# A change to a kernel

A Trainium2 kernel in Tile. Each change is traced through the code before it is run; then its result is given, and at the end why.

## The inputs

From the reference program:

~~~python
kernel_name = 'mk_hybrid_d1_jaxref_r8_484a71'
~~~

The reference program's inputs, by name, type and shape:

~~~text
L0_attn_a_x: float32 [4, 256, 512]
L0_attn_a_w_attn: float32 [1536, 512]
L0_attn_a_w_proj: float32 [512, 512]
L0_attn_a_adapter_wte: float32 [10, 512]
L0_attn_a_gating: float32 [1]
L0_attn_b_in_proj_w: float32 [18560, 512]
L0_attn_b_conv_w: float32 [10240, 1, 4]
L0_attn_b_conv_b: float32 [10240]
L0_attn_b_dt_bias: float32 [128]
L0_attn_b_A_log: float32 [128]
L0_attn_b_D: float32 [128]
L0_attn_b_norm_w: float32 [8192]
L0_attn_b_out_w: float32 [512, 8192]
L0_ffn_weight: float32 [512, 512]
L0_ffn_bias: float32 [512]
L0_ffn_centroids: float32 [64, 512]
L0_ffn_assignments: int32 [512]
~~~

## The kernel

This version passes the check below. Parts that the changes do not touch are left out, as marked.

~~~python
from contextlib import ExitStack
import numpy as np
import concourse.bass as bass
import concourse.tile as tile
from concourse import mybir
from concourse._compat import with_exitstack
F32 = mybir.dt.float32
F32R = mybir.dt.float32r
BF16 = mybir.dt.bfloat16
I32 = mybir.dt.int32
U32 = mybir.dt.uint32
AF = mybir.ActivationFunctionType
ALU = mybir.AluOpType
AX = mybir.AxisListType
PSUM = bass.MemoryType.PSUM
DRAM = bass.MemoryType.DRAM
P = 128
B, L, C = 4, 256, 512
NT = B * L
TT = NT // P
KC = C // P
NH, HD = 32, 16
# ... lines 23 to 27 left out
NCL = 64
FH = (NCL + C) // 2
# ... lines 30 to 32 left out
for _name, _w in (
    ("ident", 128), ("neg", 128), ("rot", 128), ("bdk", 2), ("bdv", 128), ("idx", 1), ("tri", 384),
# ... lines 35 to 38 left out
NCOL_KEEP = COLS["ident"][1]
NCOL_ATTN = COLS["bdv"][1]
def constants():
# ... lines 42 to 45 left out
    put("ident", np.eye(P, dtype=np.float32))
    upper = (r[None, :] >= r[:, None]).astype(np.float32)
    put("tri", np.concatenate([upper, np.ones((P, P), np.float32), upper], 1))
    put("neg", np.where(r[None, :] > r[:, None], -1e30, 0.0).astype(np.float32))
    theta = (
        np.float32(1.0)
        / np.float32(10000.0) ** (np.arange(0, HD, 2, dtype=np.float32) / np.float32(HD))
    ).astype(np.float32)
    angle = np.outer(np.arange(L, dtype=np.float32), theta).astype(np.float32)
# ... lines 55 to 59 left out
    put("bdv", (np.arange(80)[:, None] // NA == r[None, :] // HD).astype(np.float32))
# ... lines 61 to 69 left out
):
    nc = tc.nc
    load = nc.sync.dma_start
    keep = ctx.enter_context(tc.tile_pool(name="keep", bufs=1))
    dram = ctx.enter_context(tc.tile_pool(name="dram", bufs=1, space=DRAM))
    x = keep.tile([P, TT, C], F32, name="x")
    con = keep.tile([P, NCOL_KEEP], F32R, name="con")
    ident = con.bitcast(F32)
# ... lines 78 to 81 left out
    stat = ctx.enter_context(tc.tile_pool(name="stat", bufs=4))
    def split(hl, v, engine=nc.vector):
        nc.scalar.copy(hl[0], v)
        engine.tensor_tensor(hl[1], v, hl[0].bitcast(F32), ALU.subtract)
    def mm3(o, ls, rs, first=True, last=True):
        n = len(ls)
        for k in range(n):
            (lh, ll), (rh, rl) = ls[k], rs[k]
# ... lines 90 to 92 left out
    def warmed(o, vs):
        for v in vs:
            nc.tensor.matmul(o[:, : v.shape[1]], ones, v, start=True, stop=True)
    def primed(func):
        r = stat.tile([P, 6], F32, name="primed", tag="st")[:, 0:1]
        tc.keep_in_program_order(nc.scalar.activation(r, ones[:, 0:1], func))
    class Norm:
        def __init__(self, name):
            self.mv = keep.tile([P, TT, 2], F32, name=f"{name}mv")
            self.rstd = keep.tile([P, TT], F32, name=f"{name}rs")
        def stats(self, t, pin=lambda ins: ins):
            st = stat.tile([P, 6], F32, name="st", tag="st")
            pin(nc.vector.bn_stats(st, x[:, t, :]))
            pin(nc.vector.bn_aggr(self.mv[:, t, :], st))
        def root(self, a, b):
            r = self.rstd[:, a:b]
            ins = nc.scalar.activation(r, self.mv[:, a:b, 1], AF.Sqrt, bias=eps)
            nc.vector.reciprocal(r, r)
            return ins.ins
        def shift(self, a, b):
            nc.vector.scalar_tensor_tensor(
                self.mv[:, a:b, 1], self.mv[:, a:b, 0], -1.0, self.rstd[:, a:b], ALU.mult, ALU.mult
            )
        def scale_there(self, t, xn):
            nc.scalar.activation(
                xn, x[:, t, :], AF.Identity, bias=self.mv[:, t, 1:2], scale=self.rstd[:, t : t + 1]
            )
        def scale(self, t, xn):
            nc.vector.tensor_scalar(
                xn, x[:, t, :], self.mv[:, t, 0:1], self.rstd[:, t : t + 1],
                ALU.subtract, ALU.mult,
            )
        def turn(self, xn, tr, xs):
            for k in range(KC):
                nc.tensor.transpose(tr[:, k, :], xn[:, k * P : (k + 1) * P], ident)
            split(xs, tr)
        def turned(self, t, xn, tr, xs):
            self.scale(t, xn)
            self.turn(xn, tr, xs)
    class Feed:
        def __init__(self, name, w1, p2):
            self.norm = Norm(name)
            self.name, self.p2 = name, p2
            t = lambda n, s, d=F32: w1.tile(s, d, name=f"{name}{n}")
            self.bias = t("b", [P, C])
            load(self.bias, ffb.to_broadcast([P, C]))
            idx = t("i", [NCL, 1])
            load(idx, cst[:NCL, COLS["idx"][0] : COLS["idx"][1]])
            asg_i = t("a", [NCL, C], I32)
            load(asg_i, asg.to_broadcast([NCL, C]))
# ... lines 143 to 145 left out
            for k in range(KC):
                r = p2.tile([P, 2, FH], F32, name=f"{name}r", tag="fr")
                load(r, ffw[:, k])
# ... lines 149 to 152 left out
        def tile(self, t, xs, halves):
            p2 = self.p2
            pa, pb = halves
            for j, o in enumerate(halves):
                mm3(o, [[v[:, k, :] for v in xs] for k in range(KC)],
                    [[v[:, k, j, :] for v in self.w] for k in range(KC)])
            small = lambda n, w: p2.tile([P, w], F32, name=f"{self.name}{n}", tag=f"f{n}")
            nm = small("nm", 1)
            nc.vector.tensor_reduce(nm, pa[:, :NCL], AX.X, ALU.max, negate=True)
            nc.vector.tensor_scalar(nm, nm, 10.0, None, ALU.mult)
            e, se = small("e", NCL), small("se", 1)
            nc.scalar.activation(e, pa[:, :NCL], AF.Exp, bias=nm, scale=10.0, accum_out=se)
            nc.vector.reciprocal(se, se)
            hit, sel = small("hit", NCL), small("sel", 1)
            nc.vector.tensor_scalar(hit, e, se, 0.01, ALU.mult, ALU.is_gt)
            nc.vector.tensor_reduce(sel, hit, AX.X, ALU.max)
            nc.vector.tensor_tensor(self.hits, self.hits, hit, ALU.max)
            new = self.new[:, t, :]
            m = FH - NCL
            nc.vector.tensor_tensor(new[:, :m], pa[:, NCL:], self.bias[:, :m], ALU.add)
            nc.vector.tensor_tensor(new[:, m:], pb, self.bias[:, m:], ALU.add)
            nc.vector.scalar_tensor_tensor(new, new, sel, x[:, t, :], ALU.mult, ALU.add)
        def select(self, cnt, rows):
            nc.tensor.matmul(cnt, self.hits, ones, start=True, stop=True)
            csel = self.p2.tile([NCL, P], BF16, name=f"{self.name}c", tag="fc")
            nc.vector.tensor_scalar(csel, cnt, 0.5, None, ALU.is_gt)
            nc.tensor.matmul(rows, csel, self.onehot, start=True, stop=True)
            self.mask = rows.bitcast(U32)
        def take(self, t, pin=lambda ins: ins):
            pin(nc.vector.copy_predicated(x[:, t, :], self.mask, self.new[:, t, :]))
    def attention(later):
        with ExitStack() as es:
            inner = ExitStack()
            pool = lambda name, bufs, **kw: es.enter_context(tc.tile_pool(name=name, bufs=bufs, **kw))
            w1 = pool("a_w", 1)
# ... lines 188 to 196 stand in the diff
            rot = col("rot").rearrange("p (c f s d) -> p c f s d", c=2, f=2, s=2)
            identb = w1.tile([P, P], BF16, name="identb")
            negb = w1.tile([P, P], BF16, name="negb")
            gate_s = w1.tile([P, 1], F32, name="gate_s")
            wp_s = [w1.tile([P, KC, C], F32R, name=f"wp{j}") for j in range(2)]
            norm = Norm("a")
            def weights(w, src, tag, engine):
                for k in range(0, KC, 2):
                    r = p2.tile([P, 2, C], F32, name="ar", tag=tag)
                    load(r, src[:, k : k + 2, :])
                    for j in range(2):
                        split([v[:, k + j, :] for v in w], r[:, j, :], engine)
            def normed(norm, t):
                xn = p1.tile([P, C], F32, name="axn", tag="axn")
                tr = ps.tile([P, KC, P], F32, name="tr", tag="m")
                xs = [p2.tile([P, KC, P], F32R, name=f"axs{j}", tag=f"axs{j}") for j in range(2)]
                norm.turned(t, xn, tr, xs)
                return xs
            def projected(xs, w, where):
                pq = where[0].tile([P, C], F32, name="pq", tag=where[1])
                mm3(pq, [[v[:, k, :] for v in xs] for k in range(KC)],
                    [[v[:, k, :] for v in w] for k in range(KC)])
                return pq
            def rotated(pq, c, f, name):
                pv = pq.rearrange("p (h d) -> p h d", h=NH)
                cos, sin = (
                    rot[:, c, f, s, :].unsqueeze(1).to_broadcast([P, NH, HD]) for s in range(2)
                )
                t1 = p2.tile([P, NH, HD], F32, name="t1", tag="t1")
                nc.vector.tensor_tensor(t1, pv, cos, ALU.mult)
                t2 = p1.tile([P, NH, HD], F32, name="t2", tag="t2")
                hd = HD // 2
                nc.vector.tensor_tensor(t2[:, :, :hd], pv[:, :, hd:], sin[:, :, :hd], ALU.mult)
                nc.vector.tensor_tensor(t2[:, :, hd:], pv[:, :, :hd], sin[:, :, hd:], ALU.mult)
                r = p2.tile([P, NH, HD], F32, name=name, tag=name)
                nc.gpsimd.tensor_tensor(r, t1, t2, ALU.add)
                return r
            NS = 2
            stacks = [[w1.tile([P, 8, 4, HD], F32R, name=f"st{f}{i}") for i in range(NS)] for f in range(2)]
            for f in range(2):
                for v in stacks[f]:
                    nc.gpsimd.memset(v.bitcast(F32), 0.0)
# ... lines 239 to 247 stand in the diff
                    st[:n, :, LO[f], :], src, st[:n, :, 0, :].bitcast(F32), ALU.subtract
                )
                return st.rearrange("p h s d -> p (h s d)")
            wte_s = p1.tile([P, 2, C], F32, name="wte_s", tag="ya")
            wte_s = wte_s.rearrange("p c f -> p (c f)")[:, : KC * 80].rearrange("p (k a) -> p k a", k=KC)
            wt = [p1.tile([P, KC, 80], F32R, name=f"wt{j}") for j in range(2)]
            AW = 8 * NA
            akbd = w1.tile([P, 17 * AW], F32R, name="akbd")
            nc.gpsimd.memset(akbd.bitcast(F32), 0.0)
            def adapter_weights():
                pk = ps.tile([80, C], F32, name="pk", tag="m")
                mm3(pk, [[v[:, k, :] for v in wt] for k in range(KC)],
                    [[v[:, k, :] for v in wk_s] for k in range(KC)])
                ak = p2.tile([80, NH, HD], F32, name="ak", tag="t1")
                bdk = col("bdk")[:20].unsqueeze(1).unsqueeze(3).to_broadcast([20, NH // 2, 2, HD])
                nc.vector.tensor_tensor(
                    ak[:20].rearrange("p (b e) d -> p b e d", e=2),
# ... lines 265 to 271 stand in the diff
                    o = akbd[:, 4 * q * AW : (4 * q + 5) * AW].rearrange("p (j w) -> p j w", j=4)
                    nc.scalar.copy(o[:, :, : 2 * NA], tr)
            avbd = w1.tile([80, 4, P], F32, name="avbd")
            def adapter_values():
                pv = ps.tile([80, C], F32, name="pv", tag="m")
                mm3(pv, [[v[:, k, :] for v in wt] for k in range(KC)],
                    [[v[:, k, :] for v in wv_s] for k in range(KC)])
                nc.vector.tensor_tensor(
                    avbd,
                    pv.rearrange("p (s c) -> p s c", s=4),
# ... lines 282 to 290 stand in the diff
                xs = []
                for c in range(2):
                    xs.append(normed(norm, 2 * b + c))
                    yield
                    for f, w in ((0, wq_s), (1, wk_s)):
# ... lines 296 to 302 stand in the diff
                for f in range(2):
                    o = p2.tile([P, 4, L], F32R, name=f"pc{f}", tag=f"pc{f}")
                    for c in range(2):
                        s = stacked(qk[b, c, f][:, q * 8 : q * 8 + 8, :], f)
                        tr = ps.tile([P, 4, P], F32R, name="trp", tag="m")
                        for j in range(4):
                            nc.tensor.transpose(tr[:, j, :], s[:, j * P : (j + 1) * P], con)
                        cs = slice(c * P, (c + 1) * P)
                        nc.scalar.copy(o[:, :, cs], tr) if f else nc.vector.tensor_copy(o[:, :, cs], tr)
                    out.append(o)
                turned_[b, q] = out
            def adapter_scores(b, q):
                pa = ps.tile([AW, L], F32, name="pa", tag="m")
                for j in range(4):
                    n = (4 * q + j) * AW
                    nc.tensor.matmul(
                        pa, akbd[:, n : n + AW], turned_[b, q][0][:, j, :], start=(j == 0), stop=(j == 3)
                    )
                sa = p1.tile([AW, 4, P], F32, name="sa", tag="paT").rearrange("p s i -> p (s i)")[:, :L]
                nc.scalar.copy(sa, pa)
                tr = ps.tile([P, 2, AW], F32, name="tra", tag="m")
                for c in range(2):
                    nc.tensor.transpose(tr[:, c, :], sa[:, c * P : (c + 1) * P], ident[:AW, :AW])
                nc.scalar.copy(
# ... lines 327 to 410 stand in the diff
                sc = st["as"].rearrange("p c h a -> p (c h) a")
                wide = lambda v: v.unsqueeze(2).to_broadcast([P, 2 * NH, NA])
                nm = p1.tile([P, 2 * NH], F32, name="anm")
                nc.vector.tensor_reduce(nm, sc, AX.X, ALU.max, negate=True)
                nc.gpsimd.tensor_tensor(sc, sc, wide(nm), ALU.add)
                nc.scalar.activation(sc, sc, AF.Exp, scale=float(4.0 / np.sqrt(np.float32(C))))
                sa = p1.tile([P, 2 * NH], F32, name="asum")
                nc.vector.tensor_reduce(sa, sc, AX.X, ALU.add)
                nc.vector.reciprocal(sa, sa)
                nc.vector.tensor_scalar(sa, sa, gate_s, None, ALU.mult)
                nc.gpsimd.tensor_tensor(sc, sc, wide(sa), ALU.mult)
                yield
                for c in range(2):
                    pt = ps.tile([80, 4, P], F32, name="pt", tag="m")
                    for s in range(4):
                        h = c * NH + s * 8
                        nc.tensor.transpose(
                            pt[:, s, :], sc[:, h : h + 8, :].rearrange("p h a -> p (h a)"), ident
                        )
                    paT = p1.tile([80, 4, P], F32, name="paT", tag="paT")
                    nc.scalar.copy(paT, pt)
                    pa = ps.tile([P, C], F32, name="pya", tag="m")
# ... lines 433 to 437 left out
                    nc.scalar.copy(st["ya"][:, c, :], pa)
                    yield
            def closed(b, k):
                st = state[b]
                y = st["y"][:, :, k * P : (k + 1) * P]
                nc.vector.tensor_tensor(y, y, st["ya"][:, :, k * P : (k + 1) * P], ALU.add)
                tr = ps.tile([P, L], F32, name="try2", tag="m")
                for c in range(2):
                    nc.tensor.transpose(tr[:, c * P : (c + 1) * P], y[:, c, :], ident)
                split([v[:, k, :] for v in st["yT"]], tr)
            def ended(b):
                st = state.pop(b)
                pos = []
                for c in range(2):
                    pos.append(ps.tile([P, C], F32, name="po", tag="m"))
                    cs = slice(c * P, (c + 1) * P)
                    mm3(pos[c], [[v[:, k, cs] for v in st["yT"]] for k in range(KC)],
                        [[v[:, k, :] for v in wp_s] for k in range(KC)])
                for c, po in enumerate(pos):
                    t = 2 * b + c
                    ins = nc.vector.tensor_tensor(x[:, t, :], x[:, t, :], po, ALU.add)
                    if t == TT - 1:
                        tc.keep_in_program_order(ins)
                    if feed is None:
                        continue
                    feed.norm.stats(t)
                    feed.norm.root(t, t + 1)
                    if b < B - 1:
                        slow.append(fed(feed, t))
                    else:
                        late[t] = p2.tile([P, C], F32, name="axn", tag="t1")
                        feed.norm.scale(t, late[t])
                for t, xn in late.items():
                    tr = ps.tile([P, KC, P], F32, name="tr", tag="m")
                    xs = [p2.tile([P, KC, P], F32R, name=f"axs{j}", tag=f"axs{j}") for j in range(2)]
                    feed.norm.turn(xn, tr, xs)
                    late[t] = xs
            def fed(f, t):
                xs = normed(f.norm, t)
                yield
                f.tile(t, xs, [ps.tile([P, FH], F32, name="pd", tag="m") for _ in range(2)])
                yield
            xv = x_in.rearrange("(t p) c -> p t c", p=P)
            load(x[:, 0, :], xv[:, 0, :])
            load(x[:, 1, :], xv[:, 1, :])
            cs = p2.tile([P, NH, HD], F32, name="cs", tag="t1").rearrange("p h d -> p (h d)")
            load(cs[:, :P], cst[:, :NCOL_KEEP])
            nc.vector.tensor_copy(con, cs[:, :P])
            warmed(ps.tile([P, C], F32, name="warm", tag="m"), [ones] * 10)
            wpool = inner.enter_context(tc.tile_pool(name="a_p", bufs=1))
            wq_s, wk_s, wv_s = (
# ... lines 489 to 493 left out
            weights(wq_s, wq, "pc0", nc.vector)
            load(acon, cst[:, NCOL_KEEP:NCOL_ATTN])
            weights(wk_s, wk, "pc1", nc.vector)
            weights(wv_s, wv, "pc0", nc.gpsimd)
            load(x[:, 2:TT, :], xv[:, 2:TT, :])
            load(gate_s, gating.to_broadcast([P, 1]))
            load(wte_s, wte)
            nc.gpsimd.tensor_copy(identb, ident)
            nc.gpsimd.tensor_copy(negb, col("neg"))
            for _ in prepared(0):
                pass
            for t in range(2, TT):
                norm.stats(t)
            norm.root(2, TT)
            weights(wp_s, wproj, "pc1", nc.gpsimd)
            jobs, slow = [], []
            def adapter():
                split(wt, wte_s)
                adapter_weights()
                adapter_scores(0, 0)
# ... lines 514 to 555 stand in the diff
                        for v in (1, 2)
                    ))
                    for t in range(4):
# ... lines 559 to 570 stand in the diff
            for t, xs in late.items():
                feed.tile(t, xs, [ps_s.tile([P, FH], F32, name="pd", tag="sc") for _ in range(2)])
            return feed
    def mixer(feed, later):
        with ExitStack() as es, ExitStack() as inner:
            pool = lambda name, bufs, **kw: es.enter_context(tc.tile_pool(name=name, bufs=bufs, **kw))
            inside = lambda name, bufs, **kw: inner.enter_context(tc.tile_pool(name=name, bufs=bufs, **kw))
            freed = {"reuse_waits": "tile"}
            w0 = pool("m0", 1, **freed)
            po_ = pool("mo", 2, **freed)
            ps = pool("m_m", 2, space=PSUM, **freed)
            w1 = inside("m1", 1, **freed)
            pw = inside("mw", 3, **freed)
            es_y, es_p = ExitStack(), ExitStack()
            ps_y = es_y.enter_context(tc.tile_pool(name="m_y", bufs=1, space=PSUM, side="right", **freed))
            ps_p = es_p.enter_context(tc.tile_pool(name="m_p", bufs=2, space=PSUM, **freed))
            NW = win.shape[0]
            raws, pieces = {}, {}
            xs = [w1.tile([P, KC, NT], F32R, name=f"mx{i}") for i in range(2)]
            def fetch(i):
                if i < NW and i not in raws:
                    raws[i] = pw.tile([P, KC, P], F32, name="wr", tag="wr", bufs=3)
                    load(raws[i], win[i])
            def prepare(i):
                for n in range(i, i + 3):
                    fetch(n)
                if i < NW and i not in pieces:
                    pieces[i] = [pw.tile([P, KC, P], F32R, name=f"w{j}", tag=f"w{j}") for j in range(2)]
                    split(pieces[i], raws.pop(i), nc.gpsimd if i < 5 else nc.vector)
            def project(w, pp, cols):
                mm3(pp[:, cols], [[v[:, k, :] for v in w] for k in range(KC)],
                    [[v[:, k, cols] for v in xs] for k in range(KC)])
            wdt_s = pw.tile([P, KC, P], F32, name="wdt_s", tag="wr", bufs=3)
            load(wdt_s, wdt)
            wd = [pw.tile([P, KC, P], F32R, name=f"wd{i}", tag=f"w{i}") for i in range(2)]
            split(wd, wdt_s, nc.gpsimd)
            tri = w1.tile([P, 3 * P], F32, name="tri")
            load(tri, cst[:, COLS["tri"][0] : COLS["tri"][1]])
            dtb_s = w1.tile([P, 1], F32, name="dtb_s")
            load(dtb_s, dtb)
            a_s = w1.tile([P, 1], F32, name="a_s")
            load(a_s, alog)
            nc.scalar.activation(a_s, a_s, AF.Exp)
            nc.vector.tensor_scalar(a_s, a_s, -1.0, None, ALU.mult)
            prepare(0)
            prepare(1)
            cw_s = w1.tile([P, NB + 2 * G, 4], F32, name="cw_s")
            load(cw_s, cw)
            cb_s = w1.tile([P, NB + 2 * G], F32, name="cb_s")
            load(cb_s, cb)
            nw_s = w0.tile([P, NB], F32, name="nw_s")
            load(nw_s, nw)
            dh = w1.tile([P, NB], F32, name="dh")
            load(dh, dskip)
            mnorm = Norm("m")
            feed.select(
                ps.tile([NCL, P], F32, name="cnt", tag="m"),
                ps_y.tile([P, B * L], F32, name="msk", tag="pyy")[:, :C],
            )
            first = [ps_p.tile([P, NT], F32, name="pp", tag="pp") for _ in range(2)]
            xns = {}
            def normalised(p):
                quarter = lambda j, n: project((wd, pieces[0])[j], first[j], slice(n * L, (n + 1) * L))
                if p > 0:
                    quarter(0, p - 1)
                if p < B:
                    for t in (2 * p, 2 * p + 1):
                        tr = ps.tile([P, KC, P], F32, name="tr", tag="m")
                        mnorm.turn(xns.pop(t), tr, [v[:, :, t * P : (t + 1) * P] for v in xs])
                if p > 0:
                    quarter(1, p - 1)
            for p in range(B):
                pin = {"pin": tc.keep_in_program_order} if p else {}
                ts = (2 * p, 2 * p + 1)
                if p == 0:
# ... lines 646 to 649 left out
                    for t in ts:
# ... lines 651 to 654 left out
                        warmed(ps.tile([P, C], F32, name="warm", tag="m"), [x[:, t, :]])
# ... lines 656 to 667 left out
            normalised(B - 1)
            normalised(B)
            later.close()
            p2 = inside("m2", 2, **freed)
            cumd = dram.tile([H, NT], F32, name="cumd")
            col_t = w1.tile([P, H, B, 3], F32, name="col_t")
            dt_t = w1.tile([P, TT, H], F32, name="dt_t")
            pp = first[0]
            reset = p2.tile([P, NT], F32, name="reset", tag="sq")[:, :512]
            nc.gpsimd.memset(reset, 1.0)
            nc.gpsimd.memset(reset.rearrange("p (c i) -> p c i", i=P)[:, :, 0:1], 0.0)
            hs = [slice(half * 512, half * 512 + 512) for half in range(2)]
# ... lines 680 to 682 left out
            vs, es2, lgs, ss = dtile("dv", 0), dtile("de", 0), dtile("dl", 1), dtile("dsr", 1)
            for v, e, h in zip(vs, es2, hs):
                nc.scalar.activation(v, pp[:, h], AF.Identity, bias=dtb_s)
                nc.vector.scalar_tensor_tensor(e, v, -1.0, v, ALU.mult, ALU.min)
            for e in es2:
                nc.scalar.activation(e, e, AF.Exp)
            for e, lg in zip(es2, lgs):
                nc.scalar.activation(lg, e, AF.Ln, bias=ones[:, 0:1])
            for s, e in zip(ss, es2):
                nc.vector.tensor_scalar(s, e, 1.0 / 3.0, -0.5, ALU.mult, ALU.add)
                nc.vector.tensor_tensor(s, s, e, ALU.mult)
                nc.vector.scalar_tensor_tensor(s, s, 1.0, e, ALU.add, ALU.mult)
            dts, das, cums = dtile("ddt", 0), dtile("dda", 1), dtile("dcum", 0)
            for s, e, lg, v, dt, da, cum, h in zip(ss, es2, lgs, vs, dts, das, cums, hs):
# ... lines 697 to 700 left out
                nc.vector.tensor_scalar(da, dt, 0.0, a_s, ALU.max, ALU.mult)
                nc.vector.tensor_tensor_scan(cum, reset, da, 0.0, ALU.mult, ALU.add)
                load(cumd[:, h], cum)
            for half in range(2):
                cum, dt = cums[half], dts[half]
                qs = slice(half * 4, half * 4 + 4)
                bs = slice(half * 2, half * 2 + 2)
# ... lines 708 to 710 left out
                nc.vector.tensor_tensor(
                    suf, fst[:, :, P - 1 : P].to_broadcast([P, 2, P]), fst, ALU.subtract
                )
                tr = ps.tile([P, 4, P], F32, name="trd", tag="m")
                for q in range(4):
                    nc.tensor.transpose(tr[:, q, :], cum[:, q * P : (q + 1) * P], ident)
                tv = tr.rearrange("p (b c) h -> p b c h", b=2)
                for c in range(2):
                    nc.scalar.activation(
                        col_t[:, :, bs, c].rearrange("p h b -> p b h"), tv[:, :, c, :],
                        AF.Copy, scale=(-1.0, 1.0)[c],
                    )
                tr = ps.tile([P, 2, P], F32, name="trs", tag="m")
                for q in range(2):
                    nc.tensor.transpose(tr[:, q, :], suf[:, q, :], ident)
                nc.scalar.copy(col_t[:, :, bs, 2].rearrange("p h b -> p b h"), tr)
                tr = ps.tile([P, 4, P], F32, name="trd", tag="m")
                for q in range(4):
                    nc.tensor.transpose(tr[:, q, :], dt[:, q * P : (q + 1) * P], ident)
                nc.scalar.activation(dt_t[:, qs, :], tr, AF.Relu)
            silus = []
            def conv(pp, ch, tag, bufs):
# ... lines 733 to 736 left out
                av = acc.rearrange("p (b t) -> p b t", b=B)
# ... lines 738 to 746 left out
            def scores(bt, ct):
                gm = p2.tile([P, B, 3, P], F32, name="gm", tag="gm")
                for b in range(B):
                    pg = ps.tile([P, 3, P], F32, name="pg", tag="m")
                    k0, k1 = bt[:, b * L : b * L + P], bt[:, b * L + P : (b + 1) * L]
                    q1 = ct[:, b * L + P : (b + 1) * L]
                    nc.tensor.matmul(
                        pg[:, 0:2, :].rearrange("p s i -> p (s i)"), k0, ct[:, b * L : (b + 1) * L],
                        start=True, stop=True,
                    )
                    nc.tensor.matmul(pg[:, 2, :], k1, q1, start=True, stop=True)
                    nc.vector.tensor_tensor(gm[:, b], pg, tri.rearrange("p (s i) -> p s i", s=3), ALU.mult)
                return gm
            def rows(h):
# ... lines 761 to 763 left out
            def differences(h, r):
# ... lines 765 to 771 left out
                nc.gpsimd.affine_select(
                    rv[:, :, 0, :], rv[:, :, 0, :], pattern=[[0, B], [1, P]],
                    compare_op=ALU.is_ge, fill=-1e30, base=0, channel_multiplier=-1,
# ... lines 775 to 783 left out
            def turned(n, x2):
                xd = p2.tile([P, TT, P], F32, name="xd", tag="xd", bufs=1)
                for half in range(2):
                    yield xd
                    hs = slice(half * 4, half * 4 + 4)
                    tr = ps.tile([P, 4, P], F32, name="trx", tag="m")
# ... lines 790 to 799 left out
            def product(xd, es2):
                py = ps_y.tile([P, B, L], F32, name="pyy", tag="pyy")
# ... lines 802 to 875 left out
            at = {v: i for i, v in enumerate(order)}
            def projected(kind, n):
                i = at[kind, n]
                prepare(i + 1)
                prepare(i + 2)
                w = pieces.pop(i)
                if i == 0:
                    return first[1]
                pp = (
                    ps_y.tile([P, NT], F32, name="pp", tag="pyy") if (kind, n) == ("g", 0)
                    else ps_p.tile([P, NT], F32, name="pp", tag="pp")
                )
                for half in range(2):
                    project(w, pp, slice(half * 512, half * 512 + 512))
                return pp
# ... lines 891 to 897 left out
            for i in range(NB + 1):
# ... lines 899 to 901 left out
                if 1 <= i <= NB:
                    m = i - 1
                    px2, gt, xd, em = stage.pop(m)
                    py = product(xd, em)
# ... lines 906 to 965 left out
            turned_ = {}
            def fed(t):
                where = (ps_o, "po") if t == TT - 1 else (ps_d, "pd")
                feed.tile(
                    t, turned_.pop(t), [where[0].tile([P, FH], F32, name="pd", tag=where[1]) for _ in range(2)]
                )
            for t in range(TT):
# ... lines 973 to 983 left out
                tr = ps.tile([P, KC, P], F32, name="tr", tag="m")
                turned_[t] = [f2.tile([P, KC, P], F32R, name=f"gxs{j}", tag=f"gxs{j}", bufs=3) for j in range(2)]
# ... lines 986 to 1053 left out
~~~

## The check

Each version is built for the chip and then run in the instruction-level simulator with its race detector on. The run must end, and the outputs must be finite and agree with the reference within bounds. A version can fail by a data race, a semaphore race, a deadlock, NaN or inf, wrong values, a read of memory that it has not written, or a refusal by the build. The simulator fills memory that was never written with NaN and refuses most reads of bytes that still belong to an earlier tile. Tile gives a tile its slot at its first write; tiles of one tag take their slots in the order in which the code first writes them, while other ready work may be reordered; a deadlock over slots is found when the kernel is built. The race detector takes semaphore waits and drains, with what follows from them, as order. Queue order serves between TensorE's matmuls and transposes, except in the row-tile case below; on another engine it does not order a compute instruction's write after an earlier compute instruction's read, whatever the distance. It also counts as data races, when nothing orders them, two engines on one PSUM bank and 32-partition quadrant, reads included; two matmuls from different row tiles of one tiling mode into one bank and quadrant; and two Pool instructions in which different Q7 cores both read or both write the same 16 partitions, the cores being counted from each operand's start partition. A wait on an engine's compute instruction covers its earlier compute instructions. Most reads of SBUF or PSUM bytes last written under another tensor's name are refused, padding included.

## Change 1, to the kernel above

~~~diff
--- before.py
+++ after.py
@@ -188,9 +188,8 @@
             p1 = pool("a1", 1)
             p2 = pool("a2", 2)
             p3 = pool("a3", 3)
-            ps = pool("a_m", 2, space=PSUM)
-            ps_s = pool("a_s", 3, space=PSUM)
-            ps_t = pool("a_t", 2, space=PSUM)
+            ps = pool("a_m", 3, space=PSUM)
+            ps_s = pool("a_s", 4, space=PSUM)
             ps_y = pool("a_y", 1, space=PSUM)
             acon = w1.tile([P, NCOL_ATTN - NCOL_KEEP], F32, name="acon")
             col = lambda name: acon[:, COLS[name][0] - NCOL_KEEP : COLS[name][1] - NCOL_KEEP]
@@ -239,9 +238,10 @@
             turn_at = [0, 0]
             HI = (slice(0, 2), slice(0, 3, 2))
             LO = (2, 1)
-            def stacked(src, f, n=P):
-                st = stacks[f][turn_at[f] % NS]
-                turn_at[f] += 1
+            def stacked(src, f, n=P, of=None):
+                of = f if of is None else of
+                st = stacks[of][turn_at[of] % NS]
+                turn_at[of] += 1
                 v = src.unsqueeze(2)
                 nc.scalar.copy(st[:n, :, HI[f], :], v.to_broadcast([n, 8, 2, HD]))
                 nc.gpsimd.tensor_tensor(
@@ -265,7 +265,7 @@
                     pk[:20].rearrange("p (b e d) -> p b e d", e=2, d=HD), bdk, ALU.mult,
                 )
                 for q in range(4):
-                    s = stacked(ak[:20, q * 8 : q * 8 + 8, :], 1, 20)
+                    s = stacked(ak[:20, q * 8 : q * 8 + 8, :], 1, 20, 0)
                     tr = ps.tile([P, 4, 2 * NA], F32, name="tra", tag="m")
                     for j in range(4):
                         nc.tensor.transpose(tr[:, j, :], s[:20, j * P : (j + 1) * P].bitcast(F32), ident[:20, :20])
@@ -282,9 +282,12 @@
                     col("bdv")[:80].unsqueeze(1).to_broadcast([80, 4, P]),
                     ALU.mult,
                 )
-            vs = [w1.tile([P, 2, C + HD], F32, name=f"av{i}") for i in range(2)]
+            VW = HD + 1
+            vs = [w1.tile([P, 2, NH * VW + HD], F32, name=f"av{i}") for i in range(2)]
             for v in vs:
-                nc.gpsimd.memset(v[:, :, C:], 0.0)
+                nc.gpsimd.memset(v, 1.0)
+            for v in stacks[1]:
+                nc.gpsimd.memset(v[:, :, 3, 0:1].bitcast(F32), 1.0)
             qk, turned_ = {}, {}
             def prepared(b):
                 where = (ps, "m") if b else (ps_s, "sc")
@@ -296,7 +299,10 @@
                         qk[b, c, f] = rotated(projected(xs[c], w, where), c, f, f"r{f}{c}")
                         yield
                 for c in range(2):
-                    nc.scalar.copy(vs[b % 2][:, c, :C], projected(xs[c], wv_s, where))
+                    nc.scalar.copy(
+                        vs[b % 2][:, c, : NH * VW].rearrange("p (h d) -> p h d", d=VW)[:, :, :HD],
+                        projected(xs[c], wv_s, where).rearrange("p (h d) -> p h d", d=HD),
+                    )
                     yield
             def pieces(b, q):
                 out = []
@@ -327,84 +333,118 @@
                     state[b]["as"][:, :, q * 8 : q * 8 + 8, :].rearrange("p c h a -> p c (h a)"), tr
                 )
             state = {}
+            NMW = 72
             def begin(b):
                 state[b] = {
                     "as": p2.tile([P, 2, NH, NA], F32, name="as"),
-                    "rs": p2.tile([P, 2, NH], F32, name="rs"),
                     "y": p1.tile([P, 2, C], F32, name="y"),
                     "ya": p1.tile([P, 2, C], F32, name="ya", tag="ya"),
                     "yT": [p1.tile([P, KC, L], F32R, name=f"yT{j}") for j in range(2)],
                 }
-            def scores(b, u):
-                qT, kT = turned_[b, u // 2]
-                rs = state[b]["rs"]
-                es_ = [p2.tile([P, 4, (c + 1) * P], F32, name=f"e{c}", tag=f"e{c}") for c in range(2)]
-                for c in range(2):
-                    n = (c + 1) * P
-                    for pr in range(2):
-                        rows = slice(64 * pr, 64 * pr + 64)
-                        sc = ps_s.tile([P, 2, L], F32, name="sc", tag="sc")
-                        for j in range(2):
-                            blk = (u % 2) * 2 + j
-                            nc.tensor.matmul(
-                                sc[:, j, :], qT[rows, blk, c * P : (c + 1) * P], kT[rows, blk, :],
-                                start=(j == 0), stop=False,
-                            )
+            def tops(b, q):
+                qT, kT = turned_[b, q]
+                nm = p2.tile([P, 2, NMW], F32, name="nmx", tag="nmx")
+                def banks(parts):
+                    made = []
+                    for c, js in parts:
+                        n = (c + 1) * P
+                        pair = [
+                            ps_s.tile([P, len(js), n], F32, name="sc", tag="sc") for _ in range(2)
+                        ]
+                        for i, j in enumerate(js):
+                            for pr in range(2):
+                                rows = slice(64 * pr, 64 * pr + 64)
+                                nc.tensor.matmul(
+                                    pair[pr][:, i, :], qT[rows, j, c * P : (c + 1) * P], kT[rows, j, :n],
+                                    start=(i == 0), stop=False,
+                                )
+                        made += [(c, js, pr, sc) for pr, sc in enumerate(pair)]
+                    for c, js, pr, sc in made:
+                        n = (c + 1) * P
                         nc.tensor.matmul(
-                            sc[:, :, n - P : n], identb, negb.unsqueeze(1).to_broadcast([P, 2, P]),
+                            sc[:, :, n - P :], identb, negb.unsqueeze(1).to_broadcast([P, len(js), P]),
                             start=False, stop=True,
                         )
-                        nm = p3.tile([P, 2], F32, name="nmx", tag="nmx")
-                        nc.vector.tensor_reduce(nm, sc[:, :, :n], AX.X, ALU.max, negate=True)
-                        for j in range(2):
-                            h = 4 * u + 2 * j + pr
-                            nc.scalar.activation(
-                                es_[c][:, 2 * j + pr, :], sc[:, j, :n], AF.Exp,
-                                bias=nm[:, j : j + 1], accum_out=rs[:, c, h : h + 1],
+                        at = pr * 4 + js[0]
+                        nc.vector.tensor_reduce(
+                            nm[:, c, at : at + len(js)], sc, AX.X, ALU.max, negate=True
+                        )
+                banks([(1, (0, 1)), (1, (2, 3))])
+                yield
+                banks([(0, (0, 1, 2, 3))])
+                tr = ps.tile([NMW, 2, P], F32, name="trm", tag="m")
+                for c in range(2):
+                    nc.tensor.transpose(tr[:, c, :], nm[:, c, :], ident)
+                mT = p2.tile([8, 2, P], F32R, name="mT", tag="mT")
+                nc.scalar.copy(mT, tr[:8])
+                for pr in range(2):
+                    load(
+                        qT[64 * pr + 48 : 64 * pr + 49].bitcast(F32),
+                        mT[4 * pr : 4 * pr + 4].rearrange("p c i -> p (c i)").bitcast(F32),
+                    )
+                yield
+            def numerators(b, q):
+                qT, kT = turned_.pop((b, q))
+                e = es_[b, q] = [p3.tile([P, 3, 4, P], F32, name="e", tag="e") for _ in range(2)]
+                def banks(k, js):
+                    pair = [
+                        ps_s.tile([P, len(js), (2 - k) * P], F32, name="st", tag="sc") for _ in range(2)
+                    ]
+                    for i, j in enumerate(js):
+                        for pr in range(2):
+                            rows = slice(64 * pr, 64 * pr + 64)
+                            nc.tensor.matmul(
+                                pair[pr][:, i, :], kT[rows, j, k * P : (k + 1) * P], qT[rows, j, k * P :],
+                                start=(i == 0), stop=(i == len(js) - 1),
                             )
-                return es_
-            def turn(es_):
-                e0, e1 = (
-                    p2.tile([P, 4, (2 - c) * P], F32, name=f"eT{c}", tag=f"eT{c}") for c in range(2)
-                )
-                for src, k, dst in (
-                    (es_[0], 0, e0[:, :, :P]), (es_[1], 0, e0[:, :, P:]), (es_[1], 1, e1)
-                ):
-                    pt = ps_t.tile([P, 4, P], F32, name="ptr", tag="pt")
-                    for j in range(4):
-                        nc.tensor.transpose(pt[:, j, :], src[:, j, k * P : (k + 1) * P], ident)
-                    nc.scalar.copy(dst, pt) if k else nc.vector.tensor_copy(dst, pt)
-                return e0, e1
-            def weigh(b, u, eT):
-                v = vs[b % 2]
-                py = ps_y.tile([P, L], F32, name="py", tag="py")
-                for j in range(4):
-                    h = 4 * u + j
-                    nc.tensor.matmul(
-                        py[32 * j : 32 * j + 32, :], v[:, 0, h * HD : h * HD + 32], eT[0][:, j, :],
-                        start=True, stop=False,
+                    for pr, sc in enumerate(pair):
+                        js_ = slice(js[0], js[-1] + 1)
+                        if k == 0:
+                            to = e[pr][:, 0::2, js_, :].rearrange("p s j i -> p j s i")
+                            sc = sc.rearrange("p j (s i) -> p j s i", s=2)
+                        else:
+                            to = e[pr][:, 1, js_, :]
+                        nc.scalar.activation(to, sc, AF.Exp)
+                banks(0, (0, 1))
+                banks(0, (2, 3))
+                yield
+                banks(1, (0, 1, 2, 3))
+                for pr in range(2):
+                    v = e[pr][:, 0:2].rearrange("p s j i -> p (s j) i")
+                    nc.gpsimd.affine_select(
+                        v, v, pattern=[[0, 8], [1, P]],
+                        compare_op=ALU.is_ge, fill=0.0, base=0, channel_multiplier=-1,
                     )
-                for j in range(4):
-                    h = 4 * u + j
-                    nc.tensor.matmul(
-                        py[32 * j : 32 * j + 32, P:], v[:, 1, h * HD : h * HD + 32], eT[1][:, j, :],
-                        start=False, stop=True,
-                    )
-                ys = p2.tile([P, L], F32, name="ys")
+                yield
+            def weigh(b, q):
+                v, e = vs[b % 2], es_.pop((b, q))
+                py = ps_y.tile([P, 2, L], F32, name="py", tag="py")
+                for u in range(2):
+                    for k in range(2):
+                        for j in range(4):
+                            h = 8 * q + 4 * u + j
+                            w = e[j % 2][:, :, 2 * u + j // 2, :]
+                            nc.tensor.matmul(
+                                py[32 * j : 32 * j + 32, u, k * P :], v[:, k, h * VW : h * VW + 32],
+                                w[:, 1] if k else w[:, 0::2], start=(k == 0), stop=(k == 1),
+                            )
+                ys = p2.tile([P, 2, L], F32, name="ys")
                 nc.scalar.copy(ys, py)
                 return ys
-            def gathered(b, u, ys):
-                tr = ps.tile([P, 2, 4, 32], F32, name="try", tag="m")
+            def gathered(b, q, ys):
+                tr = ps.tile([P, 2, 2, 4, 32], F32, name="try", tag="m")
                 for c in range(2):
-                    nc.tensor.transpose(
-                        tr[:, c].rearrange("p h d -> p (h d)"), ys[:, c * P : (c + 1) * P], ident
-                    )
+                    for u in range(2):
+                        nc.tensor.transpose(
+                            tr[:, c, u].rearrange("p h d -> p (h d)"), ys[:, u, c * P : (c + 1) * P], ident
+                        )
                 st = state[b]
-                ry = p2.tile([P, 2, 4], F32, name="ry")
-                nc.vector.reciprocal(ry, st["rs"][:, :, 4 * u : 4 * u + 4])
+                ry = p2.tile([P, 2, 8], F32, name="ry")
+                tv = tr.rearrange("p c u h d -> p c (u h) d")
+                nc.vector.reciprocal(ry.unsqueeze(3), tv[:, :, :, HD : HD + 1])
                 nc.vector.tensor_tensor(
-                    st["y"][:, :, 64 * u : 64 * u + 64].rearrange("p c (h d) -> p c h d", h=4),
-                    tr[:, :, :, :HD], ry.unsqueeze(3).to_broadcast([P, 2, 4, HD]), ALU.mult,
+                    st["y"][:, :, P * q : P * q + P].rearrange("p c (h d) -> p c h d", h=8),
+                    tv[:, :, :, :HD], ry.unsqueeze(3).to_broadcast([P, 2, 8, HD]), ALU.mult,
                 )
             def adapted(b):
                 st = state[b]
@@ -514,42 +554,54 @@
                 yield
                 adapter_values()
                 yield
-            n = B * 8
-            es_, eTs, yss = {}, {}, {}
+            n = B * 4
+            es_, yss = {}, {}
             feed, late = None, {}
+            def aside(k):
+                for j in list(jobs):
+                    if next(j, 0) == 0:
+                        jobs.remove(j)
+                for _ in range(k):
+                    if slow and next(slow[0], 0) == 0:
+                        slow.pop(0)
             for i in range(n + 3):
+                top = iter(())
                 if i < n:
-                    b, u = divmod(i, 8)
-                    if u == 0:
+                    b, q = divmod(i, 4)
+                    if q == 0:
                         begin(b)
-                        pieces(b, 0)
                         if i == 0:
+                            pieces(b, 0)
                             jobs.append(adapter())
                         if b + 1 < B:
                             jobs.append(prepared(b + 1))
-                    if u == 6:
+                    if q == 3:
                         jobs.append(adapted(b))
-                    es_[i] = scores(b, u)
-                    if u % 2 == 0 and i > 0:
-                        adapter_scores(b, u // 2)
-                if 1 <= i <= n:
-                    eTs[i - 1] = turn(es_.pop(i - 1))
+                    top = tops(b, q)
+                num = numerators(*divmod(i - 1, 4)) if 1 <= i <= n else iter(())
+                next(top, 0)
+                next(num, 0)
+                if 0 < i < n:
+                    adapter_scores(b, q)
+                aside(1)
+                next(top, 0)
+                next(num, 0)
                 if 2 <= i <= n + 1:
-                    b, u = divmod(i - 2, 8)
-                    yss[i - 2] = weigh(b, u, eTs.pop(i - 2))
+                    yss[i - 2] = weigh(*divmod(i - 2, 4))
+                aside(2)
                 if 3 <= i:
-                    b, u = divmod(i - 3, 8)
-                    gathered(b, u, yss.pop(i - 3))
-                    if u == 6:
+                    bq = divmod(i - 3, 4)
+                    gathered(*bq, yss.pop(i - 3))
+                    if bq[1] == 2:
                         for k in range(3):
-                            closed(b, k)
-                    if u == 7:
-                        closed(b, 3)
-                        ended(b)
-                if i < n and i % 2 == 0 and (i // 2) % 4 < 3:
-                    b, u = divmod(i, 8)
-                    pieces(b, u // 2 + 1)
-                if i == n - 8:
+                            closed(bq[0], k)
+                    if bq[1] == 3:
+                        closed(bq[0], 3)
+                        ended(bq[0])
+                aside(1)
+                if i + 1 < n:
+                    pieces(*divmod(i + 1, 4))
+                if i == n - 4:
                     inner.close()
                     feed = Feed("f", *(
                         later.enter_context(tc.tile_pool(name=f"f{v}", bufs=v, side="right", reuse_waits="tile"))
@@ -559,12 +611,6 @@
                         feed.norm.stats(t)
                     feed.norm.root(0, 4)
                     slow += [fed(feed, t) for t in range(4)]
-                for j in list(jobs):
-                    if next(j, 0) == 0:
-                        jobs.remove(j)
-                for _ in range(2):
-                    if slow and next(slow[0], 0) == 0:
-                        slow.pop(0)
             for j in slow:
                 for _ in j:
                     pass
~~~

### Trace

1. The hunks, in order.
 - PSUM pools: `a_m` goes 2→3 and `a_s` 3→4, `a_t` goes, and `a_y` stays 1.
 - `stacked` gains `of`, which picks the stack buffer apart from the layout `f`.
 - Adapter keys now use `stacks[0]`.
 - `vs` widens to 17 columns per head. Both tiles are set to 1.0, and slot 3, element 0 of each `stacks[1]` head is set to 1.0.
 - The V copy becomes strided.
 - `scores`/`turn` become `tops`/`numerators`, with tiles `nmx` [128,2,72], `mT`, `e` (p3, 3 slots), and DMAs into row 48 of each half of `qT`.
 - `weigh`/`gathered` work on 8 heads, and the denominators come from the ones column.
 - The main loop runs over 16 units with `aside` calls.

2. PSUM sum. Before: 2+3+2+1 = 8 banks. After: 3+4+1 = 8. `st` [128,2,256] fp32 is 2048 bytes, [128,4,128] is 2048, `py` [128,2,256] is 2048, `try` 2·2·4·32·4 = 2048, and `trm` is 1024. Each tile is one bank, so this closes.

3. SBUF change. Gone: e0, e1, eT0, eT1 at 12288·2 = 24576, `rs` 512, ys 2048, and small ones. New: `e` 6144·3 = 18432, `mT` 2048, `nmx` 1152, ys 4096, `vs` +512. The new total is smaller, so space closes.

4. Stack layout. For q, `HI[0]` is slots 0,1 and `LO[0]` is 2; for k, slots 0,2 and 1. Slot 3 is memset: 0 for q, and 1.0 at element 0 for k. After the transpose that element is row 48 (and 112). Adapter keys now use `stacks[0]`, whose slot 3 stays zero, so `akbd` row 48 is 0 and a maximum placed in q row 48 adds 0·finite to the adapter scores. Slots 0 to 2 are rewritten by each later `stacked`. This closes.

5. `vs`: head h reads `h * VW : h * VW + 32`; the last is 31·17 = 527 to 559, inside 560. Every column is written by the memset of 1.0 and column 16 of a head stays 1.0, so output row 32j+16 is the denominator. `tv[:, :, :, HD : HD + 1]` reads it.

6. `weigh`, accumulation bits. For u=0, k=0 each quadrant j gets `start=True` and then k=1 adds on columns 128..255. u=1, k=0 clears the bank × quadrant again, but u=0 is complete by then and its data stay: the Trainium skill's PSUM page says the flag clears bits and not data. Head h = 8q+4u+j uses `e[j % 2]` and block 2u+j//2, which matches pr = parity. One doubt remains: rhs `w[:, 0::2]` is [128,2,128] against the output [32,256]. The element counts agree at 256; whether the builder wants equal ranks is not shown.

7. Are three slots of `e` too few? In iteration i, `numerators(i-1)` first-writes two tiles while the two of i-2 are still to be read by `weigh(i-2)`, later in the code. The second new tile waits for `e(i-2)[0]`. `weigh(i-2)` needs `vs`, `e(i-2)` and the `py` slot, which the copy of i-3 frees. None of these depends on the blocked Exp, and ready work may be moved ahead. No cycle is formed.

8. Row tiles: in `tops` and `numerators` the two halves (`rows` 0..63, 64..127) go to separate tiles `pair[pr]`, hence separate banks. The mask matmul in `tops` uses K=128, another tiling mode, and follows in the queue. No collision.

9. Generators. `prepared(b+1)` takes 8 steps at three per iteration. Its V copies are steps 7 and 8, in iteration 4b+2. `weigh` of the last unit of b-1 is issued at 4b+1, so `vs` is not overwritten early. `pieces(b+1,0)` comes at the end of 4b+3, after both. `turned_` is popped at i for unit i-1, after `adapter_scores` of that unit in iteration i-1; unit 0's call is in the `adapter` job at i=0. `inner.close()` at i=12 comes after `prepared(3)` ended at i=10. `slow` holds 6 jobs of 3 steps, done by i=17, before `ended(3)` at 18 takes the `axs` slots. This closes.

10. Who writes `nm`? It is `p2.tile([P, 2, NMW], ...)` with `NMW = 72`. The writer is `nm[:, c, at : at + len(js)]` with `at = pr * 4 + js[0]`.
 - c=1, js (0,1): columns 0..1 and 4..5.
 - c=1, js (2,3): columns 2..3 and 6..7.
 - c=0: columns 0..3 and 4..7.
 The union is columns 0..7 of each c. Columns 8..71 have no writer: no memset of `nm` is in the printed hunk, which holds the whole function, and the tile is created inside it.

11. Who reads it? `nc.tensor.transpose(tr[:, c, :], nm[:, c, :], ident)` with `tr` [72,2,128]. The stationary operand is all 72 columns, so 64 unwritten columns per partition are read for each c. The later `nc.scalar.copy(mT, tr[:8])` discards rows 8..71. Does the discard save it? For the values, yes: output row r depends on column r of `nm` only, so rows 0..7 are finite. The read itself still takes place, in iteration 0 at the second `next(top, 0)`. There the bytes are either never-written NaN or the remains of another tensor, and either is refused. Later trips through the two `nmx` slots meet the same bytes, still without a writer.

12. The DMA into `qT`: destination `qT[64 * pr + 48 : ...]` is [1,4,256], source `mT[4pr:4pr+4]` is [4,256]. Counts agree at 1024, and row (j, c·128+i) matches the transposed order. Whether the builder accepts the extra leading 1 is not shown. Source and destination are both SBUF, contiguous and 4-byte. The earlier `tops` matmuls read row 48 as 0; Tile orders the write after them and before `numerators`.

13. Masking: `affine_select` on slots 0:2 (diagonals c0k0 and c1k1) keeps i ≥ p, as needed. Exp of masked entries could overflow only if a future score exceeded the row maximum by about 88; inputs are not shown, so this is a small possibility.

14. Ranking. The certain fault on every schedule is the transpose over `nm[:, c, 8:72]`, met in the first unit. The rank doubts in steps 6 and 12 would come at build but rest on unseen rules. The forecast is a refused read of never-written memory; a NaN report is the next likely form.

Verdict before the run: it reads memory that it has not written, or goes out of bounds (chance of passing: 12 in 100).

### Result

The version passed the check. It also gave the right result on a Trainium2 chip.

## Why change 1 passed

A near version read memory that it had not written, or went out of bounds:

~~~text
RuntimeError: Attempt to read data for sbuf tensor as_355 (id: 70) accessed memory that's partially uninitialized
~~~

From that version to this one:

~~~diff
--- before.py
+++ after.py
@@ -582,4 +582,6 @@
                 next(top, 0)
                 next(num, 0)
+                if 0 < i < n:
+                    adapter_scores(b, q)
                 aside(1)
                 next(top, 0)
@@ -588,6 +590,4 @@
                     yss[i - 2] = weigh(*divmod(i - 2, 4))
                 aside(2)
-                if 0 < i < n:
-                    adapter_scores(b, q)
                 if 3 <= i:
                     bq = divmod(i - 3, 4)
~~~

The easiest place to break is the trace order of writer and reader of `as`. At `q == 3` the loop appends `adapted(b)`. The next `aside(1)` runs its first step, which reduces all of `sc`, 2·NH rows taken from `st["as"]`. Heads 24..31 of that tile are written only by `adapter_scores(b, 3)`. In this version `if 0 < i < n: adapter_scores(b, q)` stands before `aside(1)`. At i = 3 the calls for q = 0 (inside `adapter`), 1, 2 and 3 have therefore all been traced.

In the near version the call stood after `aside(2)`. At i = 3 the reduction was traced first, with 24 of 32 heads written. That matches "partially uninitialized" on `as_355`; the first reader of the tile in that step is the `tensor_reduce` into `anm`. Tile derives dependencies from the accesses as traced, so a later write cannot feed an earlier read. The deciding rule is this write-before-read order in the code, with the check's refusal of unwritten bytes.

The 64 unwritten columns of each `nm[:, c, :]` are really read. Both the simulator and the chip gave right results: output row r depends on column r alone, and `nc.scalar.copy(mT, tr[:8])` keeps the written eight. Why the simulator did not refuse that read is shown by no printed line or message.

The trace in hindsight. Step 11 went wrong: "either is refused". Its facts hold: columns 8..71 of `nm` have no printed writer, and the transpose reads them. What was assumed is that the simulator refuses this operand of a transpose, and step 14 called the fault certain. The stated check supports that inference, yet the run contradicts it, so the printed rules alone did not expose the error. The passing version still has the read. What the code did show is that the values are harmless, as step 11 itself found with `tr[:8]`; the confidence should have been lower.

Step 9 counted three `aside` calls per iteration but never followed `adapted(b)`. It should have set its first step, in `aside(1)` of `q == 3`, against `adapter_scores(b, 3)` on the line just above it. That was the real risk, and it closes. The byte counts of steps 2 and 3 and the generator counts of step 9 hold on recount. The rank doubts of steps 6 and 12 did not come true: the build accepted both operands.

To carry over. When generator jobs are stepped at several points of a loop, check for each step that every slice of the tile it reads has been written by calls placed earlier in the code. An unwritten part of an `nc.tensor.transpose` input whose output rows are discarded is weaker evidence of failure than an unwritten input to a reduction.
